# A change to a kernel

A Trainium2 kernel in raw Bass. Each change is traced through the code before it is run; then its result is given, and at the end why.

## The inputs

From the reference program:

~~~python
kernel_name = 'mk_recurrent_d2_jaxref_r8_4c1522'
~~~

The reference program's inputs, by name, type and shape:

~~~text
L0_attn_x: float32 [8, 512, 256]
L0_attn_Wq: float32 [256, 256]
L0_attn_Wk: float32 [64, 256]
L0_attn_Wv: float32 [64, 256]
L0_attn_Wo: float32 [256, 256]
L0_ffn_W1: float32 [1024, 256]
L0_ffn_W2: float32 [256, 1024]
L0_ffn_W3: float32 [1024, 256]
L1_attn_Wq: float32 [256, 256]
L1_attn_Wk: float32 [256, 256]
L1_attn_Wv: float32 [256, 256]
L1_attn_Wo: float32 [256, 256]
L1_attn_lambda_q1: float32 [8]
L1_attn_lambda_k1: float32 [8]
L1_attn_lambda_q2: float32 [8]
L1_attn_lambda_k2: float32 [8]
L1_attn_subln_weight: float32 [16]
L1_ffn_gate_w: float32 [8, 256]
L1_ffn_gate_bias: float32 [8]
L1_ffn_shared_gw: float32 [704, 256]
L1_ffn_shared_dw: float32 [256, 352]
L1_ffn_up_w: float32 [8, 352, 256]
L1_ffn_down_w: float32 [8, 256, 176]
~~~

## The kernel

This version passes the check below. Parts that the changes do not touch are left out, as marked.

~~~python
import math
from contextlib import ExitStack
import concourse.bass as bass
from concourse import mybir
F32 = mybir.dt.float32
F32R = mybir.dt.float32r
BF16 = mybir.dt.bfloat16
I32 = mybir.dt.int32
ALU = mybir.AluOpType
ACT = mybir.ActivationFunctionType
AX = mybir.AxisListType
P = 128
T = 512
NT = T // P
C = 256
KC = C // P
B = 8
G4 = 4
UNITS = (4, 8)
U0 = (0, UNITS[0])
U_ALL = sum(UNITS)
DH = (16, 8)
DV = 16
NV = (4, 16)
ROWS = (48, 32)
EXP_SCALE = (1.0 / math.sqrt(16), 1.0 / math.sqrt(8))
HT = (8, 14)
J_ALL = sum(HT)
SHARED_T = 3
NE = 8
EH = 176
EPS = 1e-5
LAMBDA_INIT = 0.8 - 0.6 * math.exp(-0.3 * 12)
BIG = 3.0e38
QK_MAX = 1.0e18
RSQRT_MAGIC = 1597463007.0
MROW = P - 1
PACKS = 11
SCORE_PACKS = [(0, g, 1) for g in range(4)] + [(1, g, 1) for g in range(4)] + [(2, 0, 2), (2, 2, 2), (3, 0, 4)]
MAX_PACKS = [(3, g, 1) for g in range(4)] + [(2, g, 1) for g in range(4)] + [(1, 0, 2), (1, 2, 2), (0, 0, 4)]
PACKS_TO = (4, 8, 10, 11)
SLOPES = [float((2.0 ** -0.5) ** (h + 1)) for h in range(16)]
TILE_IN = {1: 2, 2: 4, 3: 6}
TILE_AFTER = {0: 1, 1: 3, 2: 5, 3: 7, 4: 14, 5: 15, 6: 16, 7: 17, 8: 18, 9: 19, 10: 20, 11: 21}
FRONT_TILES = (8, 9, 10, 11, 12, 13)
UP_SLOTS = 3
UP_EARLY = 8
RMS_STEPS = 17
PROJ = [
# ... lines 50 to 52 left out
PASSES = ((0, 0), (0, 1), (1, 0))
UP_STEPS = KC * len(PASSES)
def layer_of(u):
    return 0 if u < UNITS[0] else 1
def last_of_layer(u):
    return u in (UNITS[0] - 1, U_ALL - 1)
def layer_tile(j):
    return (0, j) if j < HT[0] else (1, j - HT[0])
def gate_segments(n):
    r, out = P * n, []
    while r < P * n + P:
        e = r // EH
        m = min(EH * (e + 1), P * n + P) - r
        out.append((e, r - P * n, m))
        r += m
    return out
def gated_layers_kernel(nc, x_in, w0_qk, w0_v, w0_o, w_up, w0_down, w1_qk, w1_v, w1_o, w1_down,
                        w1_gate, gate_bias, lambdas, subln, c_ident, c_hadamard, c_dist, c_causal, out):
    with ExitStack() as ctx:
        def sb(name, shape, dt=F32):
            return ctx.enter_context(nc.sbuf_tensor(name, shape, dt))
        def sem(name):
            s = ctx.enter_context(nc.semaphore(name))
            body_sems.append(s)
            return s
        def clear(sems):
            first, last = sems[0].num, sems[-1].num
            assert last - first + 1 == len(sems)
            nc.sync.sem_clear(range(first, last + 1))
        body_sems = []
        dram = lambda name, shape: nc.dram_tensor(name, shape, F32, kind="Internal").ap()
# ... lines 84 to 99 left out
        dist = sb("dist", [P, T])
# ... lines 101 to 105 left out
        hbuf = sb("hbuf", [P, HT[1], T])
        probs = sb("probs", [P, 2, G4, T])
        slots = probs[:].rearrange("p a g n -> p (a g) n")
        xin = sb("xin", [P, NT, C])
        x = sb("x", [P, NT, C])
        xn = [sb("xn0", [P, NT, C]), sb("xn1", [P, NT, C])]
        xnT = [sb("xnT0", [P, 2, KC, T], F32R), sb("xnT1", [P, 2, KC, T], F32R)]
        v = [sb("v0", [P, NT, NV[0], DV + 1]), sb("v1", [P, NT, NV[1], DV + 1])]
        shared8 = sb("shared8", [P, 2048])
        estrip = shared8[:].rearrange("p (g n) -> p g n", g=G4)
        on = shared8[:].rearrange("p (t h d) -> p t h d", t=NT, h=32)
        o_sb = xn
        oT = slots[:, 6:8, :]
        ot = sb("ot", [P, T])
        tb = sb("tb", [P, T])
        fo = sb("fo", [P, NT, C])
        stats = sb("stats", [P, NT, 6])
        mv = sb("mv", [P, NT, 2])
        rstd = sb("rstd", [P, NT])
# ... lines 125 to 131 left out
        bank = [ctx.enter_context(nc.psum_tensor(f"bank{i}", [P, 512], F32)) for i in range(8)]
        MX, SC, PV, MISC, FB = bank[0:2], bank[2:4], bank[4], bank[5], bank[6:8]
# ... lines 134 to 177 left out
        s_rTc = sem("router_weights_copied")
        s_rimg = sem("router_weights_written")
        s_mp, s_mr, s_mT = two("max_scores_in_psum"), two("max_reduced"), two("max_transposed")
        s_mc, s_mrow = two("max_copied"), two("max_row_loaded")
        s_ring = {u: sem(f"ring_of_unit_{u}_loaded") for u in (0, 1)}
        s_ringn = [sem("ring_even_loaded"), sem("ring_odd_loaded")]
        s_sc = sem("scores_in_psum")
        s_exp = sem("exps_ready")
        s_es = sem("distance_factors_ready")
        s_pm = sem("probs_masked")
        s_pc2 = sem("pool_heads_probs_causal")
        s_pm2 = sem("pool_heads_probs_masked")
        s_pv = sem("pv_done")
        s_ot = sem("pv_copied")
        s_oTp = sem("outputs_transposed")
        s_rd = sem("denominators_inverted")
        s_on = sem("outputs_normalised")
        s_up = [sem(f"up_weights_loaded_{i}") for i in range(UP_SLOTS)]
        s_uppre = [sem(f"next_up_weights_loaded_{i}") for i in range(UP_SLOTS)]
# ... lines 197 to 212 left out
        def stage(i, part):
            return slots[:, 2 * i + part, :]
        def wait_images(eng, l, tiles):
            for i in range(tiles):
                eng.wait_ge(s_img[l][i], 48)
        def mx(u):
            return (0, 0) if u == 0 else (1, u - 1)
        def load_x(sp, t0):
            sp.dma_start(xin[:], x_in[t0, :].rearrange("(t p) c -> p t c", p=P)).then_inc(s_x, 16)
# ... lines 222 to 231 left out
        def ring_load(sp, u):
# ... lines 233 to 242 left out
            else:
                wait_images(sp, 1, 2 if w < 4 else 4)
                for g in range(G4):
                    sp.dma_start(qring[1][32 * g:32 * g + 32, s, g, :].bitcast(F32), q_img[1][4 * w + g]).then_inc(done, 16)
                sp.dma_start(kring[1][:, s, :].bitcast(F32),
                             k_img[1][4 * w:4 * w + 4].rearrange("g r n -> (g r) n")).then_inc(done, 16)
        def wait_ring(eng, u):
            if u == 0:
                eng.wait_ge(s_ring[0], 32)
            elif u >= 2:
                eng.wait_ge(s_ringn[u % 2], 16 * sum(2 if layer_of(i) == 0 else 5 for i in range(2 + u % 2, u + 1, 2)))
        def max_row(sp, u):
            k, n = mx(u)
            sp.wait_ge(s_mc[k], n + 1)
            sp.dma_start(qring[layer_of(u)][MROW:MROW + 1, u % 2, :, :].rearrange("a g (t n) -> a (g t) n", t=NT)
                         .bitcast(F32), mneg[:].bitcast(F32)).then_inc(s_mrow[k], 16)
        def up_load(sp, j, done=None):
            if j > UP_SLOTS:
                sp.wait_ge(s_u, j - UP_SLOTS)
            sp.dma_start(upring[:, j % UP_SLOTS].rearrange("p a h k n -> p (a h k n)").bitcast(F32), up_img[j])\
                .then_inc(done or s_up[j % UP_SLOTS], 16)
        def product(out_ap, a, b, part_a, part_b, first=0, count=KC * len(PASSES)):
            steps = [(k, pa, pb) for k in range(KC) for pa, pb in PASSES]
            for n in range(first, first + count):
                k, pa, pb = steps[n]
                last = nc.tensor.matmul(out_ap, part_a(a, pa, k), part_b(b, pb, k), start=(n == 0),
                                        stop=(n == len(steps) - 1))
            return last
        def pe_turn(pe, l, half):
            pe.wait_ge(s_xn[l], half + 1)
            if half:
                pe.wait_ge(s_xnlo[l], KC)
            for k in range(KC):
                for tt in (2 * half, 2 * half + 1):
                    last = nc.tensor.transpose(MX[k][:, tt * P:(tt + 1) * P], xn[l][:, tt, k * P:(k + 1) * P], ident[:])
            last.then_inc(s_xnTp[l], 1)
        def token_half(half):
            return slice(0, T) if half is None else slice(half * T // 2, (half + 1) * T // 2)
# ... lines 281 to 315 left out
        def pe_max_turn(pe, u):
            k, n = mx(u)
            pe.wait_ge(s_mr[k], PACKS * (n + 1))
            nc.tensor.transpose(MISC[0:G4 * NT, 0:P], nmax[:, u % 2].rearrange("p g t -> p (g t)"), ident[:])\
                .then_inc(s_mT[k], 1)
        def pe_score_pack(pe, u, i):
            l, s = layer_of(u), u % 2
            n = PACKS * u + i
            kt, g0, heads = SCORE_PACKS[i]
            w = T - P * kt
            if n >= 2:
                pe.wait_ge(s_exp, n - 1)
            if i == 0 and u:
                pe.wait_ge(s_mrow[1], 16 * u)
            nc.tensor.matmul(SC[n % 2][:, 0:heads * w].rearrange("p (g n) -> p g n", g=heads),
                             kring[l][:, s, kt * P:(kt + 1) * P],
                             qring[l][:, s, g0:g0 + heads, kt * P:T], start=True, stop=True).then_inc(s_sc, 1)
        def pe_pv(pe, u, kt):
            l = layer_of(u)
            if l == 0:
                pe.wait_ge(s_pm, 2 * (4 * u + kt + 1))
                pe.wait_ge(s_pm2, 4 * u + kt + 1)
            else:
                pe.wait_ge(s_pm, 8 * U0[1] + 4 * (u - U0[1]) + kt + 1)
            if kt == 0 and u:
                pe.wait_ge(s_ot, u)
            for g in range(G4):
                hv = u if l == 0 else 2 * (u - U0[1]) + g // 2
                last = nc.tensor.matmul(PV[32 * g:32 * g + DV + 1, kt * P:T], v[l][:, kt, hv, :],
                                        probs[:, kt % 2, g, 0:T - P * kt], start=(kt == 0),
                                        stop=(kt == NT - 1), skip_group_check=True)
            last.then_inc(s_pv, 1)
        def pe_out_turn(pe, u):
            pe.wait_ge(s_ot, u + 1)
            if not last_of_layer(u):
                pe.wait_ge(s_mc[1], u + 1)
            else:
                pe.wait_ge(s_on, u)
            for tt in range(NT):
                last = nc.tensor.transpose(MISC[:, tt * P:(tt + 1) * P], ot[:, tt * P:(tt + 1) * P], ident[:])
            last.then_inc(s_oTp, 1)
# ... lines 357 to 369 left out
        def pe_up_ahead(pe, half, first=0, count=UP_STEPS):
            product(FB[half][:], upring, xnT[0], lambda w, p, k: w[:, 0, p, half, k, :], lambda t, p, k: t[:, p, k, :],
                    first, count)
        def pe_up_between(pe, j, i, halves=2, packs=PACKS):
            for n in range(UP_STEPS * halves * i // packs, UP_STEPS * halves * (i + 1) // packs):
                pe_up(pe, j + n // (2 * UP_STEPS), n // UP_STEPS % 2, n % UP_STEPS, 1)
        def pe_router(pe, tts):
            for tt in tts:
                last = product(MX[1][:, tt * NE:(tt + 1) * NE], xnT[1], wgate,
                               lambda t, p, k: t[:, p, k, tt * P:(tt + 1) * P], lambda w, p, k: w[:, p, k, :])
            if tt == NT - 1:
                last.then_inc(s_rp, 1)
# ... lines 382 to 397 left out
        def pe_o_turn(pe, l):
            pe.wait_ge(s_on, (UNITS[0], U_ALL)[l])
            if l == 1:
                pe.wait_ge(s_rm, RMS_STEPS)
# ... lines 402 to 406 left out
        def pe_attention_out(pe, l, half):
            pe.wait_ge(s_oTs, 2 * (l + 1))
            for tt in (2 * half, 2 * half + 1):
                for k in range(KC):
                    last = nc.tensor.matmul(SC[half][:, (tt % 2) * C:(tt % 2 + 1) * C], oT[:, k, tt * P:(tt + 1) * P],
                                            wo[l][:, k, :], start=(k == 0), stop=(k == KC - 1))
            last.then_inc(s_so, 1)
        def act_turn(act, l, half):
            for k in range(KC):
                act.wait_ge(s_xnTp[l], half + 1)
                nc.scalar.copy(xnT[l][:, 0, k, half * 256:half * 256 + 256],
                               MX[k][:, half * 256:half * 256 + 256]).then_inc(s_xnhi[l], 1)
        def act_project(act, l, i):
            m = PROJ[l][i][2]
            act.wait_ge(s_pc[l], i + 1)
            nc.scalar.copy(stage(i, 0)[0:m, :].bitcast(F32R), stage(i, 1)[0:m, :]).then_inc(s_phi[l], 1)
        def act_v(act, l):
            act.wait_ge(s_vp[l], 1)
            if l == 0:
                last = nc.scalar.copy(v[0][:, :, :, 0:DV], MX[1][:, 0:256].rearrange("p (t h d) -> p t h d", t=NT, h=4))
            else:
                for i in range(2):
                    last = nc.scalar.copy(v[1][:, 2 * i:2 * i + 2, :, 0:DV],
                                          (PV, MISC)[i][:].rearrange("p (t h d) -> p t h d", t=2, h=16))
            last.then_inc(s_v[l], 1)
        def act_strips(act, u):
            for g in range(G4):
                last = nc.scalar.activation(estrip[:, g, :], dist[:], ACT.Exp, scale=-SLOPES[4 * u + g])
                if u:
                    last.then_inc(s_es, 1)
        def act_max_copy(act, u):
            k, n = mx(u)
            act.wait_ge(s_mT[k], n + 1)
            if n:
                act.wait_ge(s_mrow[1], 16 * n)
            nc.scalar.copy(mneg[:], MISC[0:G4 * NT, 0:P]).then_inc(s_mc[k], 1)
        def act_exps(act, u, i):
            n = PACKS * u + i
            kt, g0, heads = SCORE_PACKS[i]
            w = T - P * kt
            act.wait_ge(s_sc, n + 1)
            if 4 * u + kt >= 2:
                act.wait_ge(s_pv, 4 * u + kt - 1)
            if u == U0[1] and i == 0:
                wait_images(act, 1, 4)
            nc.scalar.activation(probs[:, kt % 2, g0:g0 + heads, 0:w],
                                 SC[n % 2][:, 0:heads * w].rearrange("p (g n) -> p g n", g=heads),
                                 ACT.Exp, scale=EXP_SCALE[layer_of(u)]).then_inc(s_exp, 1)
        def act_tanh(act, j):
            if j:
                act.wait_ge(s_g, j)
                act.wait_ge(s_gu, j)
            if j == HT[0]:
                act.wait_ge(s_fo, 2)
            nc.scalar.activation(tb[:], FB[0][:], ACT.Tanh, scale=0.5).then_inc(s_t, 1)
        def act_tanh_down(act, l, half):
            act.wait_ge(s_dn, 2 * l + half + 1)
            act.wait_ge(s_gu, (HT[0], J_ALL)[l])
            if half:
                act.wait_ge(s_fo, 2 * l + half)
            nc.scalar.activation(tb[:], FB[half][:], ACT.Tanh, scale=0.5).then_inc(s_t, 1)
        def act_pv_copy(act, u):
            act.wait_ge(s_pv, 4 * (u + 1))
            if u:
                act.wait_ge(s_oTp, u)
            nc.scalar.copy(ot[:], PV[:]).then_inc(s_ot, 1)
        def act_o_turn(act, l):
            for k in range(KC):
                act.wait_ge(s_oTt, 2 * l + k + 1)
                nc.scalar.copy(oT[:, k, :], (PV, MISC)[k][:]).then_inc(s_oTs, 1)
        def dve_norm(dve, l, half):
            dve_stats(dve, l, half)
            dve_apply(dve, l, half)
        def dve_stats(dve, l, half):
            src = (xin, x)[l]
            for tt in (2 * half, 2 * half + 1):
                nc.vector.bn_stats(stats[:, tt, :], src[:, tt, :]).then_inc(s_stat[l], 1)
            dve.wait_ge(s_stat[l], 2 * half + 2)
            for tt in (2 * half, 2 * half + 1):
                nc.vector.bn_aggr(mv[:, tt, :], stats[:, tt, :]).then_inc(s_aggr[l], 1)
        def dve_apply(dve, l, half):
            src = (xin, x)[l]
            dve.wait_ge(s_rstd[l], half + 1)
            for tt in (2 * half, 2 * half + 1):
                last = nc.vector.tensor_scalar(xn[l][:, tt, :], src[:, tt, :], mv[:, tt, 0:1], rstd[:, tt:tt + 1],
                                               ALU.subtract, ALU.mult)
            last.then_inc(s_xn[l], 1)
        def pool_norm(pool, l, half):
            tts = slice(2 * half, 2 * half + 2)
            pool.wait_ge(s_aggr[l], 2 * half + 2)
            nc.gpsimd.tensor_scalar(rstd[:, tts], mv[:, tts, 1], EPS, None, ALU.add).then_inc(s_veps[l], 1)
            pool.wait_ge(s_veps[l], half + 1)
            nc.gpsimd.tensor_tensor(rstd[:, tts], rstd[:, tts], minus_half[:, 0:2], ALU.pow).then_inc(s_rstd[l], 1)
        def dve_turn(dve, l, half):
            for k in range(KC):
                dve.wait_ge(s_xnhi[l], 2 * half + k + 1)
                cols = slice(half * 256, half * 256 + 256)
                nc.vector.tensor_tensor(xnT[l][:, 1, k, cols], MX[k][:, cols], xnT[l][:, 0, k, cols].bitcast(F32),
                                        ALU.subtract).then_inc(s_xnlo[l], 1)
# ... lines 506 to 514 left out
        def project_low(engine, eng, l, i):
            m = PROJ[l][i][2]
            eng.wait_ge(s_phi[l], i + 1)
            engine.tensor_tensor(stage(i, 1)[0:m, :].bitcast(F32R), stage(i, 1)[0:m, :], stage(i, 0)[0:m, :],
                                 ALU.subtract).then_inc(s_plo[l], 1)
        def dve_maxima(dve, u, i):
            qt, g0, heads = MAX_PACKS[i]
            w = P * (qt + 1)
            k, before = mx(u)
            n = PACKS * before + i
            dve.wait_ge(s_mp[k], n + 1)
            if i == 0 and before >= 2:
                dve.wait_ge(s_mT[1], before - 1)
            nc.vector.tensor_reduce(nmax[:, u % 2, g0:g0 + heads, qt],
                                    MX[n % 2][:, 0:heads * w].rearrange("p (g n) -> p g n", g=heads),
                                    AX.X, ALU.max, negate=True).then_inc(s_mr[k], 1)
        def dve_distances(dve, u, kt, g):
            w = T - P * kt
            dve.wait_ge(s_exp, PACKS * u + PACKS_TO[kt])
            if u:
                dve.wait_ge(s_es, u)
            pr = probs[:, kt % 2, g, 0:w]
            nc.vector.scalar_tensor_tensor(pr, pr, BIG, estrip[:, g, 0:w], ALU.min, ALU.mult).then_inc(s_pm, 1)
        def pool_distances(pool, u, kt):
            w = T - P * kt
            pool.wait_ge(s_exp, PACKS * u + PACKS_TO[kt])
            if u:
                pool.wait_ge(s_es, u)
            pr = probs[:, kt % 2, 2:4, :]
            nc.gpsimd.affine_select(pr[:, :, 0:P], pr[:, :, 0:P], [[0, 2], [1, P]], ALU.is_ge, 0.0, base=0,
                                    channel_multiplier=-1).then_inc(s_pc2, 1)
            pool.wait_ge(s_pc2, 4 * u + kt + 1)
            nc.gpsimd.tensor_tensor(pr[:, :, 0:w], pr[:, :, 0:w], estrip[:, 2:4, 0:w], ALU.mult).then_inc(s_pm2, 1)
        def dve_gate_half(dve, j):
            dve.wait_ge(s_t, j + 1 + (2 if j >= HT[0] else 0))
            nc.vector.scalar_tensor_tensor(hbuf[:, layer_tile(j)[1], :], tb[:], 1.0, FB[0][:], ALU.add,
                                           ALU.mult).then_inc(s_gu, 1)
        def dve_linear_half(dve, j):
            if j:
                dve.wait_ge(s_u, j)
            dve.wait_ge(s_gu, j + 1)
            h = hbuf[:, layer_tile(j)[1], :]
            nc.vector.scalar_tensor_tensor(h, h, 0.5, FB[1][:], ALU.mult, ALU.mult).then_inc(s_h, 1)
        def dve_down_half(dve, l, half):
            dve.wait_ge(s_t, (HT[0], J_ALL + 2)[l] + half + 1)
            nc.vector.scalar_tensor_tensor(fo[:, 2 * half:2 * half + 2, :].rearrange("p t c -> p (t c)"), tb[:], 1.0,
                                           FB[half][:], ALU.add, ALU.mult).then_inc(s_fo, 1)
        def dve_normalise(dve, u):
            l = layer_of(u)
            dve.wait_ge(s_oTp, u + 1)
            m = MISC[:].rearrange("p (a c) -> p a c", c=32)
            if u:
                dve.wait_ge(s_on, u)
            nc.vector.reciprocal(rden[:], m[:, :, DV]).then_inc(s_rd, 1)
            dve.wait_ge(s_rd, u + 1)
            if l == 0:
                o = o_sb[0][:, :, 64 * u:64 * u + 64].rearrange("p t (g d) -> p t g d", g=G4)
            else:
                w = u - U0[1]
                o = on[:, :, 4 * w:4 * w + 4, :]
            nc.vector.tensor_tensor(
                o, MISC[:].rearrange("p (t g c) -> p t g c", t=NT, g=G4)[:, :, :, 0:DV],
                rden[:].rearrange("p (t g) -> p t g", t=NT).unsqueeze(3).to_broadcast([P, NT, G4, DV]),
                ALU.mult).then_inc(s_on, 1)
        def dve_router(dve):
            sc, scb, top, two_, w, rep = (rt[:, i] for i in range(6))
            dve.wait_ge(s_rsg, 1)
            nc.vector.tensor_scalar(sc, sc, 1.0, 0.5, ALU.add, ALU.mult).then_inc(s_rtk, 1)
            dve.wait_ge(s_rtk, 1)
            nc.vector.tensor_tensor(scb, sc, bias_e[:].unsqueeze(1).to_broadcast([P, NT, NE]), ALU.add).then_inc(s_rtk, 1)
            dve.wait_ge(s_rtk, 2)
            for tt in range(NT):
# ... lines 587 to 594 left out
            dve.wait_ge(s_rtk, 5)
            nc.vector.scalar_tensor_tensor(w, rep, -BIG, sc, ALU.is_equal, ALU.mult).then_inc(s_rtk, 1)
            dve.wait_ge(s_rtk, 6)
            nc.vector.tensor_reduce(rs[:], w, AX.X, ALU.add).then_inc(s_rtk, 1)
            dve.wait_ge(s_rtk, 7)
            nc.vector.reciprocal(rs[:], rs[:]).then_inc(s_rtk, 1)
            dve.wait_ge(s_rtk, 8)
            nc.vector.tensor_tensor(w, w, rs[:].unsqueeze(2).to_broadcast([P, NT, NE]), ALU.mult).then_inc(s_rtk, 1)
        def dve_rms(dve):
            pair = on.rearrange("p t (h two) d -> p (t h) two d", two=2)
# ... lines 605 to 608 left out
            def step(instruction):
                nonlocal n
                n += 1
                instruction.then_inc(s_rm, 1)
                dve.wait_ge(s_rm, n)
# ... lines 614 to 625 left out
            step(nc.vector.tensor_tensor(o3, o3, y.unsqueeze(2).to_broadcast([P, 64, DV]), ALU.mult))
            nc.vector.tensor_tensor(o3, o3, gln[:].unsqueeze(1).to_broadcast([P, 64, DV]), ALU.mult).then_inc(s_rm, 1)
            assert n + 1 == RMS_STEPS
        def dve_update_x(dve, l, half):
# ... lines 630 to 632 left out
            f = fo[:, tts, :].rearrange("p t c -> p (t c)")
            nc.vector.scalar_tensor_tensor(f, SC[half][:], 0.5, f, ALU.mult, ALU.mult).then_inc(s_gx, 1)
            dve.wait_ge(s_gx, 2 * l + half + 1)
            nc.vector.tensor_tensor(x[:, tts, :], (xin, x)[l][:, tts, :], fo[:, tts, :], ALU.add).then_inc(s_xr, 1)
            dve.wait_ge(s_xr, 2 * l + half + 1)
        def act_up_high(act, t):
            s = t % n_ustage
            act.wait_ge(s_uin[s], 16 * (t // n_ustage + 1))
            nc.scalar.copy(hbuf[:, 2 * s, :].bitcast(F32R), hbuf[:, 2 * s + 1, :]).then_inc(s_uhi, 1)
        def dve_up_low(dve, t):
            s = t % n_ustage
            dve.wait_ge(s_uhi, t + 1)
            nc.vector.tensor_tensor(hbuf[:, 2 * s + 1, :].bitcast(F32R), hbuf[:, 2 * s + 1, :], hbuf[:, 2 * s, :],
                                    ALU.subtract).then_inc(s_ulo, 1)
        with nc.Block() as block:
            @block.sync
            def _(sp):
                load_x(sp, slice(0, T))
                small = ((ident[:], c_ident), (hadamard, c_hadamard), (causal_f, c_causal), (dist[:], c_dist),
                         (bias_e[:], gate_bias.partition_broadcast(P)),
                         (lam_in[:].rearrange("p a b -> p (a b)"), lambdas.partition_broadcast(P)),
                         (gln[:], subln.partition_broadcast(P)))
                for dst, src in small:
                    sp.dma_start(dst, src).then_inc(s_small, 16)
                for dst, _, src in raw:
                    sp.dma_start(dst, src.rearrange("p k n -> p (k n)")).then_inc(s_raw, 16)
                sp.dma_start(wdown[0][:], w0_down).then_inc(s_wd, 16)
                sp.wait_ge(s_zero, 1)
                sp.wait_ge(s_qz, 1)
                for s in (0, 1):
                    sp.dma_start(kring[0][MROW:MROW + 1, s, :].bitcast(F32), ones_row[0:1, :]).then_inc(s_kones, 16)
                write_images(sp, 0, range(3))
                ring_load(sp, 0)
                ring_load(sp, 1)
                for j in range(UP_SLOTS):
                    sp.wait_ge(s_uout[j], 16)
                    up_load(sp, j, s_uppre[j])
                max_row(sp, 0)
                wait_images(sp, 0, 3)
                sp.wait_ge(s_ring[1], 32)
                for j in range(UP_SLOTS):
                    sp.wait_ge(s_uppre[j], 16)
                sp.wait_ge(s_mrow[0], 16)
                sp.wait_ge(s_kones, 32)
            @block.gpsimd
            def _(pool):
                for t in range(n_ustage):
                    nc.gpsimd.dma_start(hbuf[:, 2 * t + 1, :], w_up[t]).then_inc(s_uin[t], 16)
                pool.wait_ge(s_zero, 1)
                for half in (0, 1):
                    pool_norm(pool, 0, half)
                nc.gpsimd.memset(qring[0][:].rearrange("p a g n -> p (a g n)").bitcast(F32), 0.0)
                nc.gpsimd.memset(kring[0][:].rearrange("p a n -> p (a n)").bitcast(F32), 0.0).then_inc(s_qz, 1)
                for t in range(J_ALL):
                    s = t % n_ustage
                    pool.wait_ge(s_uhi, t + 1)
                    pool.wait_ge(s_ulo, t + 1)
                    nc.gpsimd.dma_start(up_img[t], hbuf[:, 2 * s:2 * s + 2, :].rearrange("p a n -> p (a n)"))\
                        .then_inc(s_uout[s], 16)
                    if t >= 1 and t + n_ustage - 1 < J_ALL:
                        n = t + n_ustage - 1
                        pool.wait_ge(s_uout[n % n_ustage], 16 * (n // n_ustage))
                        nc.gpsimd.dma_start(hbuf[:, 2 * (n % n_ustage) + 1, :], w_up[n])\
                            .then_inc(s_uin[n % n_ustage], 16)
                    if t in (4, 5):
                        nc.gpsimd.dma_start((q_img, k_img)[t - 4][1][:, 24:32, :], zero_t).then_inc(s_pad, 16)
                    if t in (6, 8, 10):
                        dst, src = ((wo[0], w0_o), (wo[1], w1_o), (wdown[1], w1_down))[t // 2 - 3]
                        nc.gpsimd.dma_start(dst[:], src).then_inc(s_big, 16)
                pool.wait_ge(s_pad, 32)
                nc.gpsimd.dma_start(k_img[1][3:32:4, 31, :], ones_row[0:8, :]).then_inc(s_ones, 16)
                for s in range(n_ustage):
                    pool.wait_ge(s_uout[s], 16 * len(range(s, J_ALL, n_ustage)))
                pool.wait_ge(s_ones, 16)
                pool.wait_ge(s_big, 48)
            @block.tensor
            def _(pe):
                pe.wait_ge(s_small, 16 * 7)
                for half in (0, 1):
                    pe_turn(pe, 0, half)
                pe.wait_ge(s_xnlo[0], 2 * KC)
                pe.wait_ge(s_rlo, len(raw))
                for i in range(3):
                    pe_project(pe, 0, i)
                pe_v(pe, 0)
                wait_ring(pe, 0)
                pe.wait_ge(s_v[0], 1)
                pe.wait_ge(s_mask, 2)
                for i in range(PACKS):
                    pe_max_pack(pe, 0, i)
                pe_max_turn(pe, 0)
                pe.wait_ge(s_uppre[0], 16)
                for half in (0, 1):
                    pe_up_ahead(pe, half)
                nc.tensor.matmul(PV[:], zero_t[:, 0, 0:P], zero_t[:, 0, :], start=True, stop=True)
                pe.wait_ge(s_fw, 14)
                for t in range(HT[0]):
                    if t >= 2:
                        pe.wait_ge(s_hade, t - 1)
                    nc.tensor.matmul(SC[t % 2][:, 0:C], hadamard, tmp8[:, t, :], start=True, stop=True).then_inc(s_had, 1)
            @block.scalar
            def _(act):
                act.wait_ge(s_raw, 16 * len(raw))
                for stage_, w, _ in raw:
                    nc.scalar.copy(w[:, 0].rearrange("p k n -> p (k n)"), stage_).then_inc(s_rhi, 1)
                act_turn(act, 0, 0)
                act_up_high(act, 0)
                act_turn(act, 0, 1)
                act_up_high(act, 1)
                for i in range(3):
                    act_project(act, 0, i)
                    act_up_high(act, 2 + i)
                act.wait_ge(s_v0, 1)
                act_v(act, 0)
                act_strips(act, 0)
                for t in range(5, UP_EARLY):
                    act_up_high(act, t)
                act_max_copy(act, 0)
                for t in range(UP_EARLY, J_ALL):
                    act_up_high(act, t)
                    if t == UP_EARLY + 2:
                        act.wait_ge(s_lam, 3)
                        nc.scalar.activation(lam[:, 2:4], lam[:, 0:2], ACT.Exp).then_inc(s_lamx, 1)
                for t in range(HT[0]):
                    act.wait_ge(s_had, t + 1)
                    nc.scalar.copy(wdown[0][:, t, :], SC[t % 2][:, 0:C]).then_inc(s_hade, 1)
# ... lines 759 to 824 left out
        with nc.Fori(0, B, hint_back_edge=True) as b:
            with nc.Block() as block:
                @block.sync
                def _(sp):
                    def rest_of_unit(u):
                        for j in (TILE_IN.get(u), TILE_AFTER.get(u)):
                            if j is not None and UP_SLOTS < j + 2 < J_ALL:
                                up_load(sp, j + 2)
                        if not last_of_layer(u) and not last_of_layer(u + 1):
                            sp.wait_ge(s_sc, PACKS * (u + 1))
                            ring_load(sp, u + 2)
                        if not last_of_layer(u):
                            max_row(sp, u + 1)
                    up_load(sp, UP_SLOTS)
                    for u in range(UNITS[0]):
                        rest_of_unit(u)
                    up_load(sp, FRONT_TILES[0] + 2)
                    write_images(sp, 1, (0, 1))
                    ring_load(sp, UNITS[0])
                    up_load(sp, FRONT_TILES[1] + 2)
                    ring_load(sp, UNITS[0] + 1)
                    up_load(sp, FRONT_TILES[2] + 2)
                    write_images(sp, 1, (2, 3))
                    for j in FRONT_TILES[3:-1]:
                        up_load(sp, j + 2)
                    max_row(sp, UNITS[0])
                    up_load(sp, FRONT_TILES[-1] + 2)
                    load_x(sp, bass.ds((b + 1) * T, T))
                    for u in range(UNITS[0], U_ALL):
                        rest_of_unit(u)
                    sp.wait_ge(s_u, J_ALL - 1)
                    for j in range(UP_SLOTS):
                        sp.dma_start(upring[:, j].rearrange("p a h k n -> p (a h k n)").bitcast(F32), up_img[j])\
                            .then_inc(s_uppre[j], 16)
                    write_images(sp, 0, range(3))
                    ring_load(sp, 0)
                    ring_load(sp, 1)
                    for half in (0, 1):
                        if half:
                            max_row(sp, 0)
                        sp.wait_ge(s_xr, 3 + half)
                        sp.dma_start(out[bass.ds(b * T + half * T // 2, T // 2), :].rearrange("(t p) c -> p t c", p=P),
                                     x[:, 2 * half:2 * half + 2, :]).then_inc(s_out, 16)
                    wait_images(sp, 0, 3)
                    sp.wait_ge(s_ring[1], 32)
                    for j in range(UP_SLOTS):
                        sp.wait_ge(s_uppre[j], 16)
                    sp.wait_ge(s_mrow[0], 16)
                    sp.wait_ge(s_out, 32)
                @block.tensor
                def _(pe):
                    def unit(u):
                        more = not last_of_layer(u)
                        if more:
                            wait_ring(pe, u + 1)
                        for i in range(PACKS):
                            pe_score_pack(pe, u, i)
                            if more:
                                pe_max_pack(pe, u + 1, i)
                            if more and u in TILE_IN:
                                pe_up_between(pe, TILE_IN[u], i)
                            if u == UNITS[0] - 1 and i < 8:
                                pe_up_between(pe, TILE_IN[u], i, 2, 8)
                            if u == U_ALL - 1 and i < UP_STEPS:
                                pe_up(pe, TILE_AFTER[u], 0, i, 1)
                            if i == 3 and u not in U0:
                                pe_out_turn(pe, u - 1)
                            if i == (7, 5)[layer_of(u)]:
                                pe_pv(pe, u, 0)
                            if u == U_ALL - 1 and i in (5, 8):
                                pe_turn(pe, 0, (5, 8).index(i))
                        pe_pv(pe, u, 1)
                        if more:
                            if u:
                                pe.wait_ge(s_on, u)
                            pe_max_turn(pe, u + 1)
                        if u < U_ALL - 1:
                            pe_up(pe, TILE_AFTER[u], 0)
                        pe_up(pe, TILE_AFTER[u], 1)
                        pe_pv(pe, u, 2)
                        pe_pv(pe, u, 3)
# ... lines 906 to 948 left out
                    pe.wait_ge(s_pc[1], 4)
                    wait_ring(pe, UNITS[0])
                    for i in range(PACKS):
                        pe_max_pack(pe, UNITS[0], i)
# ... lines 953 to 992 left out
                def _(act):
                    def unit(u):
                        for i in range(PACKS):
                            if i == PACKS - 1 and not last_of_layer(u):
                                act_max_copy(act, u + 1)
                            act_exps(act, u, i)
                            if i == 1 and u not in U0:
                                act_pv_copy(act, u - 1)
                            if i == 1 and u == 0:
                                act_tanh(act, 0)
                            if i == 6 and u in TILE_IN:
                                act_tanh(act, TILE_IN[u])
                            if u == U_ALL - 1 and i in (6, 9):
                                act_turn(act, 0, (6, 9).index(i))
                            if u == U_ALL - 1 and i == 7:
                                act_tanh(act, TILE_AFTER[u])
                        if u < U_ALL - 1:
                            act_tanh(act, TILE_AFTER[u])
                        if u < UNITS[0] - 1:
                            act.wait_ge(s_pm, 8 * u + 8)
                            act.wait_ge(s_pm2, 4 * u + 4)
                            act_strips(act, u + 1)
                        if last_of_layer(u):
                            act_pv_copy(act, u)
                    for u in range(UNITS[0]):
                        unit(u)
                    act_tanh_down(act, 0, 0)
                    act_o_turn(act, 0)
                    act_turn(act, 1, 0)
                    act_tanh_down(act, 0, 1)
                    act_turn(act, 1, 1)
                    act_project(act, 1, 0)
                    act_project(act, 1, 1)
                    act.wait_ge(s_rp, 1)
                    nc.scalar.activation(rt[:, 0].rearrange("p t e -> p (t e)"), MX[1][:, 0:NT * NE], ACT.Tanh,
                                         scale=0.5).then_inc(s_rsg, 1)
                    act_v(act, 1)
                    act_tanh(act, FRONT_TILES[0])
                    act_project(act, 1, 2)
                    act_tanh(act, FRONT_TILES[1])
                    act_project(act, 1, 3)
                    act_tanh(act, FRONT_TILES[2])
                    act.wait_ge(s_rT, 1)
                    nc.scalar.copy(gT[:], MISC[0:NE, :]).then_inc(s_rTc, 1)
                    act_tanh(act, FRONT_TILES[3])
                    act_max_copy(act, UNITS[0])
                    for j in FRONT_TILES[4:]:
                        act_tanh(act, j)
                    for u in range(UNITS[0], U_ALL):
                        unit(u)
                    for i in range(3):
                        act_project(act, 0, i)
                    act_v(act, 0)
                    act.wait_ge(s_rm, 1)
                    act_strips(act, 0)
                    act_tanh_down(act, 1, 0)
                    act_o_turn(act, 1)
                    act_tanh_down(act, 1, 1)
                    act.wait_ge(s_mrow[1], 16 * (U_ALL - 1))
                    act_max_copy(act, 0)
                @block.vector
                def _(dve):
                    def unit(u):
                        more = not last_of_layer(u)
                        for i in range(PACKS):
                            if more:
                                dve_maxima(dve, u + 1, i)
                            if layer_of(u) == 0 and i in (4, 5, 8, 9):
                                dve_distances(dve, u, (4, 8).index(i // 4 * 4), i % 2)
                            if i == (6, 4)[layer_of(u)] and u not in U0:
                                dve_normalise(dve, u - 1)
                            if i == 1 and u == 0:
                                dve_gate_half(dve, 0)
                            if i == 2 and u == 0:
                                dve_linear_half(dve, 0)
                            if u in TILE_IN and i == 7:
                                dve_gate_half(dve, TILE_IN[u])
                        if u in TILE_IN:
                            dve_linear_half(dve, TILE_IN[u])
                        if layer_of(u) == 0:
                            for kt in (2, 3):
                                for g in (0, 1):
                                    dve_distances(dve, u, kt, g)
                        dve_gate_half(dve, TILE_AFTER[u])
                        dve_linear_half(dve, TILE_AFTER[u])
                        if last_of_layer(u) and u < U_ALL - 1:
                            dve_normalise(dve, u)
                    for u in range(UNITS[0]):
                        unit(u)
                    dve_down_half(dve, 0, 0)
                    dve_update_x(dve, 0, 0)
                    dve_norm(dve, 1, 0)
# ... lines 1085 to 1136 left out
                def weigh(pool, j):
                    n = j - HT[0] - SHARED_T
                    if n < 0:
                        return
                    pool.wait_ge(s_h, j + 1)
                    pool.wait_ge(s_gr[n % 2], 16 * sum(len(gate_segments(m)) for m in range(n % 2, n + 1, 2)))
                    h = hbuf[:, j - HT[0], :]
                    nc.gpsimd.tensor_tensor(h, h, gring[:, n % 2, :], ALU.mult).then_inc(s_hw, 1)
                def gate_load(pool, j):
                    n = j - HT[0] - SHARED_T
                    if n < 0 or j >= J_ALL:
                        return
                    if n >= 2:
                        pool.wait_ge(s_hw, n - 1)
                    for e, r, m in gate_segments(n):
                        nc.gpsimd.dma_start(gring[r:r + m, n % 2, :],
                                            gate_img[e].partition_broadcast(m)).then_inc(s_gr[n % 2], 16)
                @block.gpsimd
                def _(pool):
                    for u in range(UNITS[0]):
                        for kt in range(NT):
                            pool_distances(pool, u, kt)
                    for half in (0, 1):
                        pool_norm(pool, 1, half)
                    pool.wait_ge(s_plo[1], 2)
                    for i in (2, 3):
                        project_low(nc.gpsimd, pool, 1, i)
                    pool.wait_ge(s_rTc, 1)
                    nc.gpsimd.dma_start(gate_img, gT[:]).then_inc(s_rimg, 16)
                    pool.wait_ge(s_rimg, 16)
                    first = HT[0] + SHARED_T
                    gate_load(pool, first)
                    gate_load(pool, first + 1)
                    for j in FRONT_TILES[:-2]:
                        if j >= first:
                            weigh(pool, j)
                            gate_load(pool, j + 2)
                    for u in range(UNITS[0], U_ALL):
                        if u == U_ALL - 1:
                            for half in (0, 1):
                                pool_norm(pool, 0, half)
                        for kt in range(NT):
                            pool.wait_ge(s_exp, PACKS * u + PACKS_TO[kt])
                            pr = probs[:, kt % 2, :, 0:P]
                            nc.gpsimd.affine_select(pr, pr, [[0, G4], [1, P]], ALU.is_ge, 0.0, base=0,
                                                    channel_multiplier=-1).then_inc(s_pm, 1)
                            if u == UNITS[0] and kt < 2:
                                weigh(pool, FRONT_TILES[kt - 2])
                                gate_load(pool, FRONT_TILES[kt - 2] + 2)
                            if u > UNITS[0] and kt == 0:
                                weigh(pool, TILE_AFTER[u - 1])
                                gate_load(pool, TILE_AFTER[u - 1] + 2)
                    weigh(pool, TILE_AFTER[U_ALL - 1])
                    for i in range(3):
                        project_low(nc.gpsimd, pool, 0, i)
# ... lines 1192 to 1195 left out
def kernel(**inputs):
# ... lines 1197 to 1200 left out
    def chunks(w):
        return np.ascontiguousarray(w.T.reshape(KC, P, -1).transpose(1, 0, 2))
    def up_tiles(gate, lin):
        both = np.stack([gate, lin]).reshape(2, -1, P, KC, P)
        return both.transpose(1, 4, 0, 3, 2).reshape(-1, P, 2 * KC * P)
    def down_tiles(w):
        return np.ascontiguousarray(w.T.reshape(-1, P, C).transpose(1, 0, 2))
    hs = 352
    pad = np.zeros((SHARED_T * P - hs, C), np.float32)
    gw, up, dn = a["L1_ffn_shared_gw"], a["L1_ffn_up_w"], a["L1_ffn_down_w"]
    gate1 = np.concatenate([gw[hs:], pad, up[:, :EH].reshape(-1, C)])
    lin1 = np.concatenate([gw[:hs], pad, up[:, EH:].reshape(-1, C)])
    down1 = np.concatenate([a["L1_ffn_shared_dw"], pad.T, dn.transpose(1, 0, 2).reshape(C, -1)], axis=1)
    had = np.ones((1, 1), np.float32)
    while had.shape[0] < P:
        had = np.block([[had, had], [had, -had]])
    d = np.arange(T)[None, :] - np.arange(P)[:, None]
    dist = np.where(d >= 0, np.sqrt(np.maximum(d, 0)), 1.0e30).astype(np.float32)
    causal = np.where(np.arange(P)[None, :] <= np.arange(P)[:, None], 0.0, -BIG).astype(np.float32)
    xs = a["L0_attn_x"]
    arrays = {
        "x": np.concatenate([xs, xs[-1:]]).reshape(-1, C),
        "w0_qk": chunks(np.concatenate([a["L0_attn_Wq"], a["L0_attn_Wk"]])),
        "w0_v": chunks(a["L0_attn_Wv"]),
        "w0_o": chunks(a["L0_attn_Wo"]),
        "w_up": np.concatenate([up_tiles(a["L0_ffn_W1"], a["L0_ffn_W3"]), up_tiles(gate1, lin1)]),
        "w0_down": down_tiles(a["L0_ffn_W2"]),
# ... lines 1228 to 1241 left out
    args = [nc.dram_tensor("in_" + n, v.shape, mybir.dt.from_np(v.dtype), kind="ExternalInput").ap()
            for n, v in arrays.items()]
    out = nc.dram_tensor("out", (B * T, C), F32, kind="ExternalOutput").ap()
# ... lines 1245 to 1248 left out
~~~

## The check

Each version is built for the chip and then run in the instruction-level simulator with its race detector on. The run must end, and the outputs must be finite and agree with the reference within bounds. A version can fail by a data race, a semaphore race, a deadlock, NaN or inf, wrong values, a read of memory that it has not written, or a refusal by the build. The simulator fills memory that was never written with NaN and refuses most reads of bytes that still belong to an earlier tile.

## Change 1, to the kernel above

~~~diff
--- before.py
+++ after.py
@@ -36,7 +36,9 @@
 RSQRT_MAGIC = 1597463007.0
 MROW = P - 1
 PACKS = 11
-SCORE_PACKS = [(0, g, 1) for g in range(4)] + [(1, g, 1) for g in range(4)] + [(2, 0, 2), (2, 2, 2), (3, 0, 4)]
+SCORE_PACKS = [(0, g, 1) for g in (2, 3, 0, 1)] + [(1, g, 1) for g in (2, 3, 0, 1)] + [(2, 2, 2), (2, 0, 2), (3, 0, 4)]
+BIAS_PACKS = {2: 1, 3: 2, 6: 3, 7: 4, 9: 5, 10: 6}
+POOL_PACKS_TO = (2, 6, 9, 11)
 MAX_PACKS = [(3, g, 1) for g in range(4)] + [(2, g, 1) for g in range(4)] + [(1, 0, 2), (1, 2, 2), (0, 0, 4)]
 PACKS_TO = (4, 8, 10, 11)
 SLOPES = [float((2.0 ** -0.5) ** (h + 1)) for h in range(16)]
@@ -112,7 +114,7 @@
         xnT = [sb("xnT0", [P, 2, KC, T], F32R), sb("xnT1", [P, 2, KC, T], F32R)]
         v = [sb("v0", [P, NT, NV[0], DV + 1]), sb("v1", [P, NT, NV[1], DV + 1])]
         shared8 = sb("shared8", [P, 2048])
-        estrip = shared8[:].rearrange("p (g n) -> p g n", g=G4)
+        estrip = shared8[:].rearrange("p (a g n) -> p a g n", a=2, g=2)
         on = shared8[:].rearrange("p (t h d) -> p t h d", t=NT, h=32)
         o_sb = xn
         oT = slots[:, 6:8, :]
@@ -184,6 +186,7 @@
         s_sc = sem("scores_in_psum")
         s_exp = sem("exps_ready")
         s_es = sem("distance_factors_ready")
+        s_bs = sem("biased_scores_ready")
         s_pm = sem("probs_masked")
         s_pc2 = sem("pool_heads_probs_causal")
         s_pm2 = sem("pool_heads_probs_masked")
@@ -324,7 +327,11 @@
             kt, g0, heads = SCORE_PACKS[i]
             w = T - P * kt
             if n >= 2:
-                pe.wait_ge(s_exp, n - 1)
+                before, j = divmod(n - 2, PACKS)
+                if layer_of(before) == 0 and j in BIAS_PACKS and j < PACKS - 1:
+                    pe.wait_ge(s_bs, len(BIAS_PACKS) * before + BIAS_PACKS[j])
+                else:
+                    pe.wait_ge(s_exp, n - 1)
             if i == 0 and u:
                 pe.wait_ge(s_mrow[1], 16 * u)
             nc.tensor.matmul(SC[n % 2][:, 0:heads * w].rearrange("p (g n) -> p g n", g=heads),
@@ -333,10 +340,10 @@
         def pe_pv(pe, u, kt):
             l = layer_of(u)
             if l == 0:
-                pe.wait_ge(s_pm, 2 * (4 * u + kt + 1))
+                pe.wait_ge(s_exp, PACKS * u + PACKS_TO[kt])
                 pe.wait_ge(s_pm2, 4 * u + kt + 1)
             else:
-                pe.wait_ge(s_pm, 8 * U0[1] + 4 * (u - U0[1]) + kt + 1)
+                pe.wait_ge(s_pm, 4 * (u - U0[1]) + kt + 1)
             if kt == 0 and u:
                 pe.wait_ge(s_ot, u)
             for g in range(G4):
@@ -430,10 +437,10 @@
                                           (PV, MISC)[i][:].rearrange("p (t h d) -> p t h d", t=2, h=16))
             last.then_inc(s_v[l], 1)
         def act_strips(act, u):
-            for g in range(G4):
-                last = nc.scalar.activation(estrip[:, g, :], dist[:], ACT.Exp, scale=-SLOPES[4 * u + g])
-                if u:
-                    last.then_inc(s_es, 1)
+            for g in (2, 3):
+                last = nc.scalar.activation(estrip[:, u % 2, g - 2, :], dist[:], ACT.Exp, scale=-SLOPES[4 * u + g])
+            if u:
+                last.then_inc(s_es, 1)
         def act_max_copy(act, u):
             k, n = mx(u)
             act.wait_ge(s_mT[k], n + 1)
@@ -444,14 +451,22 @@
             n = PACKS * u + i
             kt, g0, heads = SCORE_PACKS[i]
             w = T - P * kt
-            act.wait_ge(s_sc, n + 1)
-            if 4 * u + kt >= 2:
-                act.wait_ge(s_pv, 4 * u + kt - 1)
+            pr = probs[:, kt % 2, g0:g0 + heads, 0:w]
+            scores = SC[n % 2][:, 0:heads * w].rearrange("p (g n) -> p g n", g=heads)
+            scale = EXP_SCALE[layer_of(u)]
+            biased = layer_of(u) == 0 and i in BIAS_PACKS
+            if not biased or i == PACKS - 1:
+                act.wait_ge(s_sc, n + 1)
+                if 4 * u + kt >= 2:
+                    act.wait_ge(s_pv, 4 * u + kt - 1)
             if u == U0[1] and i == 0:
                 wait_images(act, 1, 4)
-            nc.scalar.activation(probs[:, kt % 2, g0:g0 + heads, 0:w],
-                                 SC[n % 2][:, 0:heads * w].rearrange("p (g n) -> p g n", g=heads),
-                                 ACT.Exp, scale=EXP_SCALE[layer_of(u)]).then_inc(s_exp, 1)
+            if biased and i == PACKS - 1:
+                nc.scalar.activation(pr[:, 2:4], scores[:, 2:4], ACT.Exp, scale=scale)
+                pr = pr[:, 0:2]
+            if biased:
+                act.wait_ge(s_bs, len(BIAS_PACKS) * u + BIAS_PACKS[i])
+            nc.scalar.activation(pr, pr if biased else scores, ACT.Exp, scale=scale).then_inc(s_exp, 1)
         def act_tanh(act, j):
             if j:
                 act.wait_ge(s_g, j)
@@ -528,23 +543,29 @@
             nc.vector.tensor_reduce(nmax[:, u % 2, g0:g0 + heads, qt],
                                     MX[n % 2][:, 0:heads * w].rearrange("p (g n) -> p g n", g=heads),
                                     AX.X, ALU.max, negate=True).then_inc(s_mr[k], 1)
-        def dve_distances(dve, u, kt, g):
+        def dve_bias(dve, u, i):
+            n = PACKS * u + i
+            kt, g0, _ = SCORE_PACKS[i]
             w = T - P * kt
-            dve.wait_ge(s_exp, PACKS * u + PACKS_TO[kt])
-            if u:
-                dve.wait_ge(s_es, u)
-            pr = probs[:, kt % 2, g, 0:w]
-            nc.vector.scalar_tensor_tensor(pr, pr, BIG, estrip[:, g, 0:w], ALU.min, ALU.mult).then_inc(s_pm, 1)
+            dve.wait_ge(s_sc, n + 1)
+            if 4 * u + kt >= 2:
+                dve.wait_ge(s_pv, 4 * u + kt - 1)
+            heads = (g0,) if kt < 2 else (0, 1)
+            for g in heads:
+                last = nc.vector.scalar_tensor_tensor(probs[:, kt % 2, g, 0:w], dist[:, 0:w],
+                                                      -SLOPES[4 * u + g] / EXP_SCALE[0],
+                                                      SC[n % 2][:, (g - g0) * w:(g - g0 + 1) * w], ALU.mult, ALU.add)
+            last.then_inc(s_bs, 1)
         def pool_distances(pool, u, kt):
             w = T - P * kt
-            pool.wait_ge(s_exp, PACKS * u + PACKS_TO[kt])
+            pool.wait_ge(s_exp, PACKS * u + POOL_PACKS_TO[kt])
             if u:
                 pool.wait_ge(s_es, u)
             pr = probs[:, kt % 2, 2:4, :]
             nc.gpsimd.affine_select(pr[:, :, 0:P], pr[:, :, 0:P], [[0, 2], [1, P]], ALU.is_ge, 0.0, base=0,
                                     channel_multiplier=-1).then_inc(s_pc2, 1)
             pool.wait_ge(s_pc2, 4 * u + kt + 1)
-            nc.gpsimd.tensor_tensor(pr[:, :, 0:w], pr[:, :, 0:w], estrip[:, 2:4, 0:w], ALU.mult).then_inc(s_pm2, 1)
+            nc.gpsimd.tensor_tensor(pr[:, :, 0:w], pr[:, :, 0:w], estrip[:, u % 2, :, 0:w], ALU.mult).then_inc(s_pm2, 1)
         def dve_gate_half(dve, j):
             dve.wait_ge(s_t, j + 1 + (2 if j >= HT[0] else 0))
             nc.vector.scalar_tensor_tensor(hbuf[:, layer_tile(j)[1], :], tb[:], 1.0, FB[0][:], ALU.add,
@@ -1000,6 +1021,10 @@
                                 act_pv_copy(act, u - 1)
                             if i == 1 and u == 0:
                                 act_tanh(act, 0)
+                            if i == 3 and u < UNITS[0] - 1:
+                                if u:
+                                    act.wait_ge(s_pm2, 4 * u)
+                                act_strips(act, u + 1)
                             if i == 6 and u in TILE_IN:
                                 act_tanh(act, TILE_IN[u])
                             if u == U_ALL - 1 and i in (6, 9):
@@ -1008,10 +1033,6 @@
                                 act_tanh(act, TILE_AFTER[u])
                         if u < U_ALL - 1:
                             act_tanh(act, TILE_AFTER[u])
-                        if u < UNITS[0] - 1:
-                            act.wait_ge(s_pm, 8 * u + 8)
-                            act.wait_ge(s_pm2, 4 * u + 4)
-                            act_strips(act, u + 1)
                         if last_of_layer(u):
                             act_pv_copy(act, u)
                     for u in range(UNITS[0]):
@@ -1055,10 +1076,10 @@
                     def unit(u):
                         more = not last_of_layer(u)
                         for i in range(PACKS):
+                            if layer_of(u) == 0 and i in BIAS_PACKS:
+                                dve_bias(dve, u, i)
                             if more:
                                 dve_maxima(dve, u + 1, i)
-                            if layer_of(u) == 0 and i in (4, 5, 8, 9):
-                                dve_distances(dve, u, (4, 8).index(i // 4 * 4), i % 2)
                             if i == (6, 4)[layer_of(u)] and u not in U0:
                                 dve_normalise(dve, u - 1)
                             if i == 1 and u == 0:
@@ -1069,10 +1090,6 @@
                                 dve_gate_half(dve, TILE_IN[u])
                         if u in TILE_IN:
                             dve_linear_half(dve, TILE_IN[u])
-                        if layer_of(u) == 0:
-                            for kt in (2, 3):
-                                for g in (0, 1):
-                                    dve_distances(dve, u, kt, g)
                         dve_gate_half(dve, TILE_AFTER[u])
                         dve_linear_half(dve, TILE_AFTER[u])
                         if last_of_layer(u) and u < U_ALL - 1:
@@ -1215,7 +1232,7 @@
     while had.shape[0] < P:
         had = np.block([[had, had], [had, -had]])
     d = np.arange(T)[None, :] - np.arange(P)[:, None]
-    dist = np.where(d >= 0, np.sqrt(np.maximum(d, 0)), 1.0e30).astype(np.float32)
+    dist = np.where(d >= 0, np.sqrt(np.maximum(d, 0)), 1.0e38).astype(np.float32)
     causal = np.where(np.arange(P)[None, :] <= np.arange(P)[:, None], 0.0, -BIG).astype(np.float32)
     xs = a["L0_attn_x"]
     arrays = {
~~~

### Trace

1. The hunks, in order.
- `SCORE_PACKS` now orders heads 2, 3, 0, 1. `BIAS_PACKS` and `POOL_PACKS_TO` are new.
- `estrip` becomes `(a g n)`, 2x2x512 over `shared8`.
- `s_bs` is a new semaphore.
- `pe_score_pack` changes its wait for SC bank reuse. `pe_pv` changes its waits on `s_exp` and `s_pm`.
- `act_strips` writes two heads, alternating by unit, with one `s_es` increment.
- `act_exps` takes biased packs from `probs`, and splits pack 10.
- `dve_bias` replaces `dve_distances`. `pool_distances` has new counts and a new strip index.
- Strips move to i == 3 in the ACT unit. The DVE unit loses the distance calls. `dist` masks with 1e38.

2. Pack tables. Packs 0,1 are kt0 g2,g3, and packs 2,3 are g0,g1. Packs 4,5 are kt1 g2,g3, and 6,7 are g0,g1. Pack 8 is kt2 heads 2-3, pack 9 is kt2 heads 0-1, and pack 10 is kt3 with all heads. `POOL_PACKS_TO = (2, 6, 9, 11)` therefore covers heads 2 and 3 for each kt. `PACKS_TO = (4, 8, 10, 11)` still covers all four heads. `BIAS_PACKS` numbers 2,3,6,7,9,10 as 1..6, one `s_bs` increment per call.

3. Space and shape. 2*2*512 = 2048 fills `shared8` exactly. Pool reads `estrip[:, u % 2, :, 0:w]`, [P,2,w], against `pr[:, :, 0:w]`, the same shape. SBUF does not grow.

4. Arithmetic of the bias. exp(s·qk)·exp(-m·d) equals exp(s·(qk - (m/s)·d)), and the code uses `-SLOPES/EXP_SCALE[0]` with 0.25. The largest slope, 0.7071, gives 2.83. Is 2.83 * 1e38 finite? It is 2.83e38, below 3.4e38, so ordinary scores keep the sum finite. Times 0.25, the exponential is 0. The smallest slope among DVE heads is h=13, 2^-7, giving -3.1e36, which still masks. Strips with m ≤ 0.354 times 1e38 are finite too. Pool zeroes the diagonal block by `affine_select` before multiplying, so no inf meets a zero there.

5. Operands of `dve_bias`. in0 is `dist` in SBUF, in1 is one PSUM slice, the scalar is an immediate, and the output is fp32 SBUF. That is a single PSUM tensor input, which is legal. Slice for pack 9, g=1: w=256, columns 256:512. Pack 10, g=1: columns 128:256. Both match.

6. Probs slots. `dve_bias` waits `s_pv` ≥ 4u+kt-1, so the product of tile 4u+kt-2 has finished. Unit 1 kt0: `s_pv` ≥ 3, the pv of unit 0 kt2. ACT skips its own `s_pv` wait on biased packs other than pack 10, but `s_bs` follows the DVE wait. `pe_pv` waits `s_exp`, raised only after the in-place exponential, and `s_pm2` for pool heads. That closes the slots.

7. SC reuse. Pack n waits on the reader of n-2. For n-2 at j = 2,3,6,7,9 the sole reader is DVE, and `s_bs` is awaited. Unit 1 pack 0: divmod(9,11) = (0,9), so `s_bs` ≥ 5, right. Unit 1 pack 1: j=10, so `s_exp` ≥ 11, whose ACT instruction follows both the first ACT read and the wait on `s_bs` ≥ 6. Unit 4 pack 0 gives (3,9), `s_bs` ≥ 23, reached.

8. Strips. In unit u at i == 3, ACT writes `estrip[(u+1)%2]` after `s_pm2` ≥ 4u, meaning pool has finished unit u-1, the previous user of that half. Pool in unit u waits `s_es` ≥ u, and each unit adds one. At the end `act_strips(act, 0)` still waits `s_rm` ≥ 1, and the first rms step is partly unseen; it writes less than before. The removed `s_pm` wait guarded DVE readers of strips, which no longer exist.

9. `s_pm` counts. Only the layer 1 pool code now increments it, once per kt. Unit 4 kt0 waits 1, unit 11 kt3 waits 32, and 8*4 = 32 are made. Any use in left-out lines cannot be judged.

10. Deadlock over pack 10, unit 0. DVE bias 10 waits `s_pv` ≥ 2. PE issues score pack 10 after `s_exp` ≥ 9, then `pe_pv(u, 1)`, which needs `s_exp` ≥ 8 and `s_pm2` ≥ 2. ACT can finish pack 9 without pv 1, and then sits in `act_max_copy(act, 1)`. That needs the max turn, which needs DVE maxima 10, behind bias 10. PE reaches pv 1 before the max turn, so the chain moves. The middle unit 2 has the same order, with `s_pm2` ≥ 8 met before strips. The waits inside `pe_max_pack` are left out.

11. Who reads the SC bank during pack 10? DVE waits `s_sc` ≥ n+1 and reads `SC[n % 2]` columns 0:256. ACT waits the same `s_sc` and issues `nc.scalar.activation(pr[:, 2:4], scores[:, 2:4], ...)` on columns 256:512, all 128 partitions, before its `s_bs` wait. Is there an order between them?

12. For u = 0, 1, 2 there is. `act_max_copy(act, u + 1)` comes just before `act_exps(act, u, 10)`; its `s_mT` comes from the max turn, which waits for `s_mr` of maxima 10, issued on DVE behind bias 10. The strictly FIFO DVE queue has completed bias 10 by then, so ACT reads afterward.

13. For u = 3 the condition `not last_of_layer(u)` is false, so there is no max copy. n = 43, bank SC[1]. ACT has passed pack 9 through `s_bs` ≥ 23, then waits `s_sc` ≥ 44 and `s_pv` ≥ 14. DVE, after bias 9, waits exactly `s_sc` ≥ 44 and `s_pv` ≥ 14. Both are released by the same PE events, and neither waits for the other. The `s_bs` ≥ 24 wait is behind the first ACT read. The two reads share bank and quadrants with disjoint columns.

14. Is that harmful although both only read? The Trainium skill's PSUM page says that two different engines on one bank and quadrant collide, ScalarE read with VectorE read included, with disjoint columns no protection. Elsewhere in the printed code such pairs are serialised: `dve_turn` waits `s_xnhi`, `pe_turn` half 1 waits `s_xnlo` even though its columns differ, and `dve_gate_half` waits `s_t`. The new access departs from that pattern.

15. Weighing. Values, slot reuse, counts and progress close on printed lines, apart from what steps 8, 9 and 10 leave to left-out lines. The one open place on the printed lines is the unordered ACT and DVE access of SC[1] in unit 3, pack 10, present in every loop trip. The doubt is whether the detector counts two reads of one bank as a conflict. The forecast is a PSUM bank conflict reported there, with considerable uncertainty.

Verdict before the run: it fails with a data race (chance of passing: 46 in 100).

### Result

The version failed with a data race.

~~~text
PsumBankConflict: PSUM bank conflict (core 0): Activation READ(bank3) and the earlier DVE READ(bank3) both use PSUM bank 3, partitions 0-31, and nothing orders them: the earlier instruction is DVE instruction #173 and engine Activation is only synchronized with DVE instructions through #171.
Prior Instruction I-3433 : DVE TensorScalarPtr out=[dt.float32@probs_set+2560:[[4096, 128], [1, 128]]] in=[dt.float32@dist_set:[[512, 128], [1, 128]], -0.03125000000000003, dt.float32@bank3_set+128:[[512, 128], [1, 128]]] op0=AluOpType.mult reverse0=False op1=AluOpType.add reverse1=False apply_transpose=False is_tensor_scalar_addr=False is_scalar_tensor_tensor=True is_tensor_tensor_scan=False negate_second_output=False  update:S[biased_scores_ready]++1
Current Instruction I-2809 : ACT Activation wait:S[pv_done]>=14 out=[dt.float32@probs_set+3072:[[4096, 128], [512, 2], [1, 128]]] in=[dt.float32@bank3_set+256:[[512, 128], [1, 256]], 0, 0.25, 0] func=ActivationFunctionType.Exp 
~~~

## Trying a fix

Step 13 already found it: bank3 is SC[1], DVE instruction #173 is the g = 1 `dve_bias` read at +128, and the Activation waiting `pv_done` >= 14 reads +256. The `s_bs` wait has to precede both ACT instructions of pack 10.

~~~diff
--- before.py
+++ after.py
@@ -462,9 +462,9 @@
             if u == U0[1] and i == 0:
                 wait_images(act, 1, 4)
+            if biased:
+                act.wait_ge(s_bs, len(BIAS_PACKS) * u + BIAS_PACKS[i])
             if biased and i == PACKS - 1:
                 nc.scalar.activation(pr[:, 2:4], scores[:, 2:4], ACT.Exp, scale=scale)
                 pr = pr[:, 0:2]
-            if biased:
-                act.wait_ge(s_bs, len(BIAS_PACKS) * u + BIAS_PACKS[i])
             nc.scalar.activation(pr, pr if biased else scores, ACT.Exp, scale=scale).then_inc(s_exp, 1)
         def act_tanh(act, j):
~~~

In unit 3, `s_bs` >= 24 comes after both DVE reads of pack 10, so the ACT read of columns 256:512 follows them. DVE reaches that increment without needing any ACT instruction of pack 10: its `s_pv` >= 14 needs only `s_exp` >= 41. No count changes, and the same wait stood one instruction later, so no new deadlock is expected. What remains is a hidden second fault, perhaps a use of `s_pm` or `estrip` in left-out lines. Chance of passing: 88 in 100.

The patched version passed the check.

The pass bears out the missing order as the only fault that the check met; the patched version was not run on a chip. The patch cures the fault, giving up only unit 3's overlap of the two reads. The forecast's "`s_pv` >= 14 needs only `s_exp` >= 41" is false: `pe_pv` also waits for `s_pm2` >= 14, and score pack 10, before it in PE's queue, waits for `s_exp` >= 42. Neither needs ACT's pack 10.

## Why change 1 failed

The deciding rule is in the Trainium skill's PSUM page: two engines on one bank and quadrant collide, reads against reads and disjoint columns included, with an error and mostly wrong data. Before the change ACT alone read the scores in SC, so no such pair existed. A chip would be harmed whenever the accesses overlap (not run).

The trace in hindsight. Steps 13 and 14 decided it and hold, and step 12 fits the message's silence on units 0 to 2.

The result settles the doubt of step 15: the checker counts two reads of one bank. Step 8 on the first rms step, step 9 on unseen `s_pm` uses and step 10 on `pe_max_pack` rested on left-out lines. The patched version passed with all three unchanged, so the check found no fault in them, though no printed line shows why.

To carry over. When a change makes a second engine read or write a PSUM bank in the same 32-partition quadrant, look for an order between the two accesses, direct or through other engines, even on disjoint columns, and check the last unit of a layer, where a conditional step that ordered the others is skipped.
